# A change to a kernel

A Trainium2 kernel in raw Bass. Each change is traced through the code before it is run; then its result is given, and at the end why.

## The kernel

This version passes the check below. Parts that the changes do not touch are left out, as marked.

~~~python
from contextlib import ExitStack
import numpy as np
import concourse.bass as bass
from concourse import mybir
ALU = mybir.AluOpType
ACT = mybir.ActivationFunctionType
F32 = mybir.dt.float32
F32R = mybir.dt.float32r
F16 = mybir.dt.float16
I32 = mybir.dt.int32
AX_X = mybir.AxisListType.X
P = 128
HEADS, DH = 16, 64
UNITS = 4
HPU = HEADS // UNITS
PPU = HPU // 2
# ... lines 17 to 19 left out
def xattn_ffn_kernel(nc, x, ctx, wq0, wk0, wv0, wo0, bo0, w_gate, w_up, w_down,
                     wq1, wk1, wv1, wo1, bo1, rhs, out):
    B, NQ, D = x.shape
    NK, DC = ctx.shape[1], ctx.shape[2]
    INNER = HEADS * DH
    HID = w_gate.shape[0]
    QT = NQ // P
    KT = D // P
    MT = INNER // P
    HC = HID // P
    HALF = MT // 2
    DCR = DC - P
    TOK = B * NK
    HB = 4
    HG = HB * NK
    GRP = 2 * HG
    NG = TOK // GRP
    SUB = [(0, P), (P, P), (2 * P, HG - 2 * P)]
    VR = (GRP + P - 1) // P
    SUBV = [(t * P, min(P, GRP - t * P)) for t in range(VR)]
# ... lines 40 to 42 left out
    W_UP = 64.0
    Q_DOWN, O_DOWN = DH ** -0.5 / W_UP, 1.0 / W_UP
# ... lines 45 to 48 left out
    with stack:
        def sb(name, shape, dt, where=stack):
            return where.enter_context(nc.sbuf_tensor(name, shape, dt))
# ... lines 52 to 54 left out
        vals_d = [nc.dram_tensor(f"vals_{l}", (2, TOK, INNER), F16).ap() for l in range(2)]
# ... lines 56 to 77 left out
        psum = stack.enter_context(nc.psum_tensor("psum", [P, 8, 512], F32))
        x16 = sb("x16", [P, QT, 2, D], F16)
        xT = [sb(f"xT{i}", [P, QT, 2, KT, P], F16) for i in range(2)]
        kb = [sb(f"kb{g}", [P, 2, 2, HALF, NK], F16) for g in range(2)]
        qT_h = [sb(f"qT_h{i}", [P, PPU, NQ], F16) for i in range(2)]
        qT_l = [sb(f"qT_l{i}", [P, PPU, NQ], F16) for i in range(2)]
        p16 = [sb(f"p16_{i}", [P, QT, 2, HPU, P], F16) for i in range(2)]
        nmr = [sb(f"nmr{i}", [P, QT], F32) for i in (1, 2, 3)]
        SC = psum[:, 0:2, 0:HPU * NK]
        OV = psum[:, 4, :].rearrange("p (a q) -> p a q", q=NQ)
# ... lines 88 to 93 stand in the diff
        raw_16 = raw_f2[:, :].bitcast(F16)
        w16 = [raw_16[:, i * HID:(i + 1) * HID] for i in range(4)]
        r_amax = sb("r_amax", [P, KT], F32, early)
        r_scale = sb("r_scale", [P, KT], F32, early)
# ... lines 98 to 117 stand in the diff
        s_kl = sem("s_kl")
        s_kp = sem("s_kp")
# ... lines 120 to 131 left out
        for l, (wk, wv) in enumerate(((wk0, wv0), (wk1, wv1))):
# ... lines 133 to 161 left out
        s_kv = sem("s_kv")
        s_kvh = sem("s_kvh")
        s_kvf = sem("s_kvf")
        s_sk = [sem(f"s_sk{i}") for i in range(2)]
        s_sv = [sem(f"s_sv{t}") for t in range(VR)]
        HALVES = INNER // 512
        KVL = 2 * MT + VR * HALVES
# ... lines 169 to 174 stand in the diff
                    for m in range(MT):
                        yield l, "k", m, half
                for t in range(VR):
                    for hf in range(HALVES):
                        yield l, "v", t, hf
        def kv_bank(j, kind, a):
            if kind == "k":
                return psum[:, 2 + j % RING, 0:HG]
            return psum[0:SUBV[a][1], 2 + j % RING, 0:512]
# ... lines 184 to 186 left out
        def kv_place(part, kind, a, b):
            if kind == "k":
                return ks[b][:, :, a // HALF, part, a % HALF, :]
            return vs[0:SUBV[a][1], part, a, b * 512:(b + 1) * 512]
# ... lines 191 to 198 left out
        s_q, s_qh, s_ql = sem("s_q"), sem("s_qh"), sem("s_ql")
        s_var = [sem(f"s_var{i}") for i in range(3)]
# ... lines 201 to 206 stand in the diff
        def turned_rows(b, part):
            return xT[home(b)][:, :, part, :, :]
        def batch_of(ap, b):
            return ap[bass.ds(b, 1)].rearrange("o p t d -> (o p) t d")
        def load_keys(sp, g, b, l):
            for a in range(2):
                rows = slice(a * DH, (a + 1) * DH)
                sp.dma_start(kb[g][rows, a].rearrange("p r m k -> p (r m k)"),
                             keys_d[l][rows, b, g].rearrange("p r m k -> p (r m k)")).then_inc(s_kb[g], 16)
        def turn_rows(sp, b, like):
            sp.wait_ge(s_x16l, b)
            if like <= 4:
                after(sp, s_q, UNITS * (like - 1))
            else:
                sp.wait_ge(s_q, UNITS * b)
            sp.dma_start_transpose(xT[home(like)][:, :, :, :, :].rearrange("p t r k q -> p (t r k) q"),
                                   x16[:, :, :, :].rearrange("p t r d -> p (t r d)")).then_inc(s_xd, 16)
        def turn(pe, dst, src):
            for k in range(KT):
                for t in range(QT):
                    last = pe.transpose(dst[:, k, t * P:(t + 1) * P], src[:, t, k * P:(k + 1) * P],
                                        (ident if src.dtype == F32 else ident16)[:, :])
            return last
        def product(pe, o, w, x, halved, **flags):
            if not halved:
                return pe.matmul(o, w, x, **flags)
            for b in range(2):
                last = pe.matmul(o[b * DH:(b + 1) * DH], w[:, b * DH:(b + 1) * DH], x, **flags)
            return last
        def queries(pe, u, l, b, o, halved):
            for a in range(PPU):
                w = slice((u * PPU + a) * P, (u * PPU + a + 1) * P)
                oo = o[:, a, :].rearrange("p (t q) -> p t q", q=P)
                terms = [(ww, part, k) for k in range(KT) for ww, part in
                         ((wq_h[l], 0), (wq_h[l], 1), (wq_l[l], 0))]
                for q, (ww, part, k) in enumerate(terms):
                    last = product(pe, oo, ww[:, k, w], xT[home(b)][:, :, part, k, :], halved, start=(q == 0),
                                   stop=(q == len(terms) - 1))
            last.then_inc(s_q, 1)
        def high(act, dst, src, scale=1.0):
            return act.activation(dst, src, ACT.Copy, scale=scale)
# ... lines 248 to 251 left out
        def cast_rows(act, b):
            act.wait_ge(s_xn, QT * (b + 1))
            after(act, s_xd, 16 * (b - 1))
            high(act, x16[:, :, 0, :], xn).then_inc(s_x16h, 1)
# ... lines 256 to 270 left out
        def shift(dve, k, mv, rs, count):
            dve.wait_ge(s_inv[k], count)
            dve.scalar_tensor_tensor(out=nmr[k][:, :], in0=mv[:, :, 0], scalar=-1.0, in1=rs[:, :],
                                     op0=ALU.mult, op1=ALU.mult).then_inc(s_nmr[k], 1)
        def low_rows(dve, b):
            dve.wait_ge(s_x16h, b)
            low(dve, x16[:, :, 1, :], xn, x16[:, :, 0, :]).then_inc(s_x16l, 1)
        def inverse(pool, k, ve, rs, count):
# ... lines 279 to 285 stand in the diff
        WEIGHTS_AFTER = {(1, 0, 2): 0, (1, 0, 3): 1, (1, 1, 4): 2, (2, 0, 0): 3, (2, 0, 3): 5}
        SPLIT_AT = {(0, 20): 0, (0, 23): 1, (1, 29): 0, (1, 33): 1, (2, 29): 0, (2, 33): 1}
        with nc.Block() as block:
            @block.sync
            def _(sp):
                def load_half(n):
                    for (t0, rows), t in zip(SUB, range(3)):
                        src = ctx_t[n * HG + t0:n * HG + t0 + rows, :]
                        sp.dma_start(cx[n][0:rows, t, 0:DC], src).then_inc(s_cx[n], 16)
                def load_group(g):
                    t1 = (VR - 1) * P
                    src = ctx_t[g * GRP:(g + 1) * GRP, :]
                    sp.dma_start(cg[:, 0:VR - 1, :], src[0:t1, :].rearrange("(t p) c -> p t c", p=P)).then_inc(s_cg, 16)
                    sp.dma_start(cg[0:GRP - t1, VR - 1, :], src[t1:GRP, :]).then_inc(s_cg, 16)
# ... lines 300 to 328 left out
                def store_keys(i, l, half):
                    sp.wait_ge(s_kvf, RING + i * KVT + l * KVL + (half + 1) * MT)
# ... lines 331 to 334 left out
                def store_values(i, l, t):
                    t0, rows = SUBV[t]
                    sp.wait_ge(s_kvf, RING + i * KVT + l * KVL + 2 * MT + (t + 1) * HALVES)
                    for part in range(2):
                        sp.dma_start(vals_d[l][part, i * GRP + t0:i * GRP + t0 + rows, :],
                                     vs[0:rows, part, t, :]).then_inc(s_sv[t], 16)
# ... lines 341 to 368 left out
                for t in range(2, VR):
# ... lines 370 to 374 left out
                load_keys(sp, 1, 0, 0)
                sp.wait_ge(s_xn, QT * 2)
# ... lines 377 to 383 stand in the diff
                for t, value in ((ident, 0.0), (ident16, 0.0), (half_neg, -0.5), (eps, EPS)):
                    pool.memset(t[:, :], value).then_inc(s_z, 1)
# ... lines 386 to 389 left out
                for n in range(2):
                    pool.wait_ge(s_cx[n], 48)
                    for rows, ts in ((P, slice(0, 2)), (SUB[2][1], slice(2, 3))):
                        pool.tensor_copy(cx[n][0:rows, ts, DC:2 * P], cx[n][0:rows, ts, P:DC]).then_inc(s_cxd, 1)
                for done, j in ((0, 6), (3, 7)):
                    _, hi, lo, rows = kv_items[j]
                    pool.wait_ge(s_k[j], 16 * len(kv_items[j][0]))
                    pool.tensor_scalar(kv_raw[j], kv_raw[j], W_UP, None, ALU.mult).then_inc(s_kp, 1)
# ... lines 398 to 400 left out
                    pool.tensor_tensor(lo, kv_raw[j][0:rows, :], hi[0:rows, :], ALU.subtract).then_inc(s_kp, 1)
# ... lines 402 to 419 left out
                def paced(j):
                    pool.wait_ge(s_kvf, RING + j)
# ... lines 422 to 441 left out
            def _(act):
# ... lines 443 to 445 left out
                def split_half(n):
                    at, par = slice(n % 2 * HG, (n % 2 + 1) * HG), n // 2 % 2
                    act.wait_ge(s_ct, 2 * n + 1)
                    act.activation(c0h[par][:, at], psum[:, 0, 0:HG], ACT.Copy).then_inc(s_ch, 1)
# ... lines 450 to 452 left out
                    act.activation(c1[par][0:DCR, at], psum[0:DCR, 1, 0:HG], ACT.Copy).then_inc(s_ch, 1)
# ... lines 454 to 460 left out
                def high_tile(i, j, l, kind, a, b):
                    if kind == "k" and a == 0:
                        after(act, s_sk[b], 16 * (2 * i + l))
                    if kind == "v" and b == 0:
                        after(act, s_sv[a], 32 * (2 * i + l))
                    act.wait_ge(s_kv, i * KVT + j + 1)
                    act.activation(kv_place(0, kind, a, b), kv_source(j, kind, a), ACT.Copy,
                                   scale=O_DOWN).then_inc(s_kvh, 1)
# ... lines 469 to 471 left out
                def qo_high(k):
                    _, hi, lo, scale = qo_items[k]
# ... lines 474 to 480 stand in the diff
                        if i == 0 and j in WEIGHT_AT:
# ... lines 482 to 484 left out
                        if (i, j) in QO_AT:
                            qo_high(QO_AT[i, j])
                        if (i, j) == (NG - 1, 21):
                            act.wait_ge(s_xt, 1)
                            high(act, turned_rows(0, 0),
                                 FIRST.rearrange("p k (t q) -> p t k q", q=P)).then_inc(s_xh, 1)
                        if (i, j) == (NG - 1, 28):
                            act.wait_ge(s_q, 1)
                            high(act, qT_h[0][:, :, :], RG[0], Q_DOWN).then_inc(s_qh, 1)
                        if (i, j) == (NG - 1, 35):
# ... lines 495 to 498 left out
            def _(dve):
                def kv_low(j):
                    _, hi, lo, rows = kv_items[j]
                    dve.wait_ge(s_kh, j + 1)
                    dve.scalar_tensor_tensor(out=lo, in0=kv_raw[j][0:rows, :], scalar=W_UP, in1=hi[0:rows, :],
                                             op0=ALU.mult, op1=ALU.subtract).then_inc(s_kl, 1)
                def split_half(n):
                    at, par = slice(n % 2 * HG, (n % 2 + 1) * HG), n // 2 % 2
                    dve.wait_ge(s_ch, 3 * n + 1)
                    dve.tensor_tensor(c0l[par][:, at], psum[:, 0, 0:HG], c0h[par][:, at],
                                      ALU.subtract).then_inc(s_cl, 1)
                    dve.wait_ge(s_ch, 3 * n + 3)
                    dve.tensor_tensor(c1[par][DCR:P, at], psum[DCR:P, 1, 0:HG], c1t[DCR:P, :],
                                      ALU.subtract).then_inc(s_cl, 1)
                def split_group(g, part):
                    dve.wait_ge(s_cgh, 2 * (g - 1) + part + 1)
# ... lines 515 to 518 left out
                def low_tile(i, j, l, kind, a, b):
                    dve.wait_ge(s_kvh, i * KVT + j + 1)
                    dve.scalar_tensor_tensor(out=kv_place(1, kind, a, b), in0=kv_source(j, kind, a), scalar=O_DOWN,
                                             in1=kv_place(0, kind, a, b), op0=ALU.mult,
                                             op1=ALU.subtract).then_inc(s_kvf, 1)
# ... lines 524 to 526 left out
                def convert(j):
# ... lines 528 to 533 left out
                    if len(turned[j][1]) == KT:
                        o = o.rearrange("p (k t q) -> p k t q", k=KT, q=P)
                        i = i.rearrange("p (t k q) -> p k t q", k=KT, q=P)
                        for k in range(KT):
                            last = dve.tensor_copy(o[:, k], i[:, k])
                    else:
                        last = dve.tensor_copy(o, i)
                    last.then_inc(s_int, 1)
                def qo_low(k):
                    _, hi, lo, scale = qo_items[k]
                    dve.wait_ge(s_wh, k + 1)
                    dve.scalar_tensor_tensor(out=lo, in0=qo_raw[k], scalar=scale,
                                             in1=hi, op0=ALU.mult, op1=ALU.subtract).then_inc(s_wl, 1)
                def scales_of_rhs():
# ... lines 548 to 551 left out
                    dve.tensor_scalar(r_scale[:, :], r_amax[:, :], 1e-12, 1.0 / INT8_MAX, ALU.max,
                                      ALU.mult).then_inc(s_rq, 1)
# ... lines 554 to 557 left out
                    for t in range(KT):
                        dve.tensor_scalar(r_q[:, t, :], rt[:, t, :], r_inv[:, t:t + 1], INT8_MAX, ALU.mult,
                                          ALU.min).then_inc(s_rq, 1)
                def round_rhs():
# ... lines 562 to 564 left out
                    dve.tensor_scalar(r_q, r_q2, MAGIC, None, ALU.subtract).then_inc(s_rq, 1)
                def spread_scale(t):
# ... lines 567 to 570 left out
                    dve.tensor_scalar(r_sp, ident[:, :], 0.0, r_scale[:, t:t + 1], ALU.mult, ALU.add).then_inc(s_rq, 1)
                def place_rhs():
# ... lines 573 to 579 stand in the diff
                        if i == 0 and j in WEIGHT_AT:
                            kv_low(WEIGHT_AT[j])
# ... lines 582 to 605 left out
                        if (i, j) == (3, 18):
                            dve.wait_ge(s_rs, 1)
                            for t in range(QT):
                                dve.tensor_scalar(xn[:, t, :], x_in[:, t, :], mv1[:, t, 0:1], rs1[:, t:t + 1],
                                                  ALU.subtract, ALU.mult).then_inc(s_xn, 1)
# ... lines 611 to 614 left out
                        if (i, j) == (3, 28):
                            dve.wait_ge(s_qh, 1)
                            low_q(dve, 0, RG[0]).then_inc(s_ql, 1)
# ... lines 618 to 626 left out
            def _(pe):
                def turn_half(n):
# ... lines 629 to 631 left out
                    for k in range(2):
                        for (t0, rows), t in zip(SUB, range(3)):
                            last = pe.transpose(psum[:, k, t0:t0 + rows], cx[n % 2][0:rows, t, k * P:(k + 1) * P],
                                                ident[0:rows, 0:rows])
                        last.then_inc(s_ct, 1)
                def first_tiles():
                    h0, l0, h1 = c0h[0][:, 0:HG], c0l[0][:, 0:HG], c1[0][:, 0:HG]
                    for q, (w, r, s_need, need) in enumerate((
# ... lines 640 to 647 left out
                        for j in range(RING):
                            last = pe.matmul(kv_bank(j, "k", j), w[:, j * P:(j + 1) * P], r, start=(q == 0),
                                             stop=(q == 4))
                            if q == 4:
                                last.then_inc(s_kv, 1)
                def tile_product(i, j, l, kind, a, b):
# ... lines 654 to 663 left out
                    pe.wait_ge(s_kvf, i * KVT + j + 1)
                    o = kv_bank(j, kind, a)
                    h0, l0, h1 = c0h[par], c0l[par], c1[par]
                    if kind == "k":
                        w, ts = slice(a * P, (a + 1) * P), slice(b * HG, (b + 1) * HG)
                        terms = [(kf_h[0][l][:, w], h0[:, ts]), (kf_h[0][l][:, w], l0[:, ts]),
                                 (kf_l[0][l][:, w], h0[:, ts]), (kf_h[1][l][:, w], h1[:, ts]),
                                 (kf_l[1][l][:, w], h1[:, ts])]
                    else:
                        w = slice(b * 512, (b + 1) * 512)
                        ts = slice(SUBV[a][0], SUBV[a][0] + SUBV[a][1])
                        terms = [(h0[:, ts], kf_h[2][l][:, w]), (l0[:, ts], kf_h[2][l][:, w]),
                                 (h0[:, ts], kf_l[2][l][:, w]), (h1[:, ts], kf_h[3][l][:, w]),
                                 (h1[:, ts], kf_l[3][l][:, w])]
                    for q, (lhsT, r) in enumerate(terms):
                        last = pe.matmul(o, lhsT, r, start=(q == 0), stop=(q == len(terms) - 1))
                    last.then_inc(s_kv, 1)
                def turn_rhs():
                    pe.wait_ge(s_rr, 16)
                    pe.wait_ge(s_cl, 4)
                    for t in range(KT):
                        for k in range(KT):
                            last = pe.transpose(psum[:, 0, t * D + k * P:t * D + (k + 1) * P],
                                                rhs_raw[:, k * D + t * P:k * D + (t + 1) * P], ident[:, :])
                    last.then_inc(s_rt, 1)
                def turn_back():
                    pe.wait_ge(s_rq, 7)
                    for k in range(KT):
                        for t in range(KT):
                            last = pe.transpose(psum[:, 1, k * D + t * P:k * D + (t + 1) * P],
                                                r_q[:, t, k * P:(k + 1) * P], ident[:, :])
                    last.then_inc(s_rt, 1)
                def turn_scales(t, steps):
                    pe.wait_ge(s_rq, steps)
                    pe.transpose(psum[:, 0, t * P:(t + 1) * P], r_sp, ident[:, :]).then_inc(s_rt, 1)
                pe.sem_inc(s_kvf, RING)
# ... lines 700 to 706 stand in the diff
                            tile_product(i, j, *tile)
                        if i == 0 and j == 3:
# ... lines 709 to 766 left out
        s_pt = [sem(f"s_pt{i}") for i in range(UNITS)]
# ... lines 768 to 777 left out
        mid_rows = mid_d.rearrange("b (t p) d -> b p t d", p=P)
        out_rows = out.rearrange("b (t p) d -> b p t d", p=P)
# ... lines 780 to 785 stand in the diff
        LOW_DVE = (1, 4)
        LOW_POOL = tuple(c for c in range(HC) if c not in LOW_DVE)
        def uses(lay):
            out = []
            for u in range(UNITS):
                if lay[(u + 2) // UNITS] is not None:
# ... lines 792 to 842 left out
        for first, last in LOOPS:
            assert (last - first) % 2 == 0
            assert all(kinds[h] == kinds[first] for h in range(first, last))
        def bodies(eng, body, steps=(2, 2)):
            done = 0
            for (first, last), step in zip(LOOPS, steps):
                for h in range(done, first):
                    body(h, h, *kinds[h])
                with eng.Fori(first, last, step) as h:
                    for i in range(step):
                        body(h + i if i else h, first, *kinds[first])
                done = last
            for h in range(done, NB + 2):
                body(h, h, *kinds[h])
        with nc.Block() as block:
            @block.sync
            def _(sp):
                def load_values(g, at, l):
# ... lines 861 to 866 stand in the diff
                    sp.wait_ge(s_pl, QT * k + t + 1)
                    sp.dma_start_transpose(pT[v][:, :, t * P:(t + 1) * P],
                                           p16[v % 2][:, t, :, :, :].rearrange("p r h k -> p (r h k)")).then_inc(
                                               s_pt[v], 16)
                def turn_second_rows(b):
                    sp.wait_ge(s_x216l, b + 1)
                    after(sp, s_g, HC * b)
                    sp.dma_start_transpose(x2T[:, :, :, :, :].rearrange("p t r k q -> p (t r k) q"),
# ... lines 875 to 888 stand in the diff
                    if lay[-3] == 0:
                        b_mid = h - 3
                    if lay[-2] == 1:
                        b_out = h - 2 - B
                    if lay[-1] is not None:
                        b_res = h - 1 - lay[-1] * B
                    if lay[0] is not None:
                        at_own = (h - lay[0] * B) * NK
                    if lay[2] == 1:
# ... lines 898 to 903 stand in the diff
                            after(sp, s_x1, h - 1)
# ... lines 905 to 907 left out
                        if u == 0 and lay[0] is not None and like > 0:
                            sp.wait_ge(s_s, QT * n)
                            load_keys(sp, 1, h - lay[0] * B, lay[0])
                        if u == 2 and lay[1] is not None:
                            sp.wait_ge(s_s, QT * (n + 2))
                            load_keys(sp, 0, h + 1 - lay[1] * B, lay[1])
                        if turning:
                            turn_probabilities(n + u - 1, (u - 1) % UNITS, 0)
# ... lines 916 to 931 left out
                        if turning:
                            turn_probabilities(n + u - 1, (u - 1) % UNITS, 1)
# ... lines 934 to 941 left out
                        if u == 3 and lay[2] == 0 and like <= 2:
                            turn_rows(sp, h + 2, like + 2)
# ... lines 944 to 949 stand in the diff
                sp.wait_ge(s_ys, 16 * (B + 1))
                sp.wait_ge(s_yo, 16 * B)
            @block.tensor
            def _(pe):
                def scores(k, u, t, k_need, halved):
# ... lines 955 to 959 left out
                    for a in range(PPU):
                        o = SC[:, t, a * 2 * NK:(a + 1) * 2 * NK].rearrange("p (a k) -> p a k", k=NK)
                        ts = slice(t * P, (t + 1) * P)
                        for q, (w, part) in enumerate(((qT_h[i], 0), (qT_h[i], 1), (qT_l[i], 0))):
                            last = product(pe, o, w[:, a, ts], kb[u // 2][:, :, part, u % 2 * PPU + a, :], halved,
                                           start=(q == 0), stop=(q == 2))
                    last.then_inc(s_s, 1)
                def project(k, u, l):
                    pe.wait_ge(s_ol, k + 1)
                    for t in range(QT):
                        for a in range(PPU):
                            ts, m = slice(t * P, (t + 1) * P), u * PPU + a
                            for q, (oo, ww) in enumerate(((oT_h[u % 2], wo_h[l]), (oT_l[u % 2], wo_h[l]),
                                                          (oT_h[u % 2], wo_l[l]))):
                                first = u == 0 and t == 0 and a == 0 and q == 0
                                last = product(pe, OA[:, t, :], oo[:, a, ts], ww[:, m, :], l == 0 or u != 1,
                                               start=first, stop=(u == UNITS - 1 and a == PPU - 1 and q == 2),
                                               skip_group_check=True)
                    if u == UNITS - 1:
                        last.then_inc(s_oa, 1)
                def weigh_values(k, u, v_need, p_need):
# ... lines 981 to 983 left out
                    for a in range(PPU):
                        for q, (part, pp) in enumerate(((0, 0), (0, 1), (1, 0))):
                            for b in range(2):
                                hd = 2 * a + b
                                c = (u % 2 * HPU + hd) * DH
                                last = pe.matmul(OV[b * DH:(b + 1) * DH, a, :], vb[u // 2][:, part, c:c + DH],
                                                 pT[u][0:NK, pp * HPU + hd, :], start=(q == 0), stop=(q == 2))
                    last.then_inc(s_pv, 1)
                def gate_up(c, o):
                    for a, w in ((0, wgT), (1, wuT)):
                        oo = o[:, a, :].rearrange("p (t q) -> p t q", q=P)
                        terms = [(k, part) for k in range(KT) for part in range(2)]
                        for q, (k, part) in enumerate(terms):
                            last = product(pe, oo, w[:, k, c * P:(c + 1) * P], x2T[:, :, part, k, :], True,
                                           start=(q == 0), stop=(q == len(terms) - 1))
                    last.then_inc(s_g, 1)
                def down(t, o):
                    terms = [(c, hh) for c in range(HC) for hh in (hT_h, hT_l)]
                    for q, (c, hh) in enumerate(terms):
                        last = product(pe, o[:, 0, :], hh[:, c, t * P:(t + 1) * P], wdT[:, c, :], True, start=(q == 0),
                                       stop=(q == len(terms) - 1))
                    last.then_inc(s_d, 1)
                def quantised(t, o):
                    for k in range(KT):
# ... lines 1008 to 1013 stand in the diff
                        where, before = plan[use]
                        if before is not None:
                            pe.wait_ge(*released(before[0], h + before[1]))
                        return RG[where]
                    for u in range(UNITS):
                        three, four = lay[(u - 3) // UNITS], lay[-1]
                        if u == 0 and lay[-3] == 0:
                            gate_up(4, bank("gu", 4))
                        if lay[0] is not None:
# ... lines 1023 to 1029 left out
                        if ("q", u) in plan:
# ... lines 1031 to 1034 left out
                            queries(pe, (u + 2) % UNITS, lay[(u + 2) // UNITS], like + (u + 2) // UNITS, bank("q", u), True)
# ... lines 1036 to 1039 left out
                        if lay[0] is not None:
# ... lines 1041 to 1044 left out
                            pe.wait_ge(s_nl, 16 * (h + 2 - B))
                            turn(pe, bank("turned_x", 0), xn).then_inc(s_xt, 1)
# ... lines 1047 to 1052 stand in the diff
                        if four is not None:
                            if u == 0:
# ... lines 1055 to 1057 left out
                            pe.wait_ge(s_qi, h - 1 - B)
                            turn(pe, as_f16(bank("turned_q", 0)), q_i).then_inc(s_qt, 1)
# ... lines 1060 to 1067 stand in the diff
                bodies(pe, body, (1, 2))
            @block.scalar
            def _(act):
                def body(h, like, lay, plan):
                    n = UNITS * h
                    def bank(*use):
                        return RG[plan[use][0]]
# ... lines 1075 to 1080 left out
                    def high_hidden(c, b):
# ... lines 1082 to 1084 left out
                        high(act, hT_h[:, c, :], hf[:, c % 2, :]).then_inc(s_hh, 1)
                    def exponentials(k, i, t):
                        act.wait_ge(s_m, QT * k + t + 1)
                        after(act, s_p, QT * (k - 2) + t + 1)
                        for b in range(HPU):
                            last = act.activation(ex[i][:, t, b, :], SC[:, t, b * NK:(b + 1) * NK], ACT.Exp,
                                                  bias=nmax[i][:, t, b:b + 1], accum_out=den[i][:, t, b:b + 1])
                        last.then_inc(s_e, 1)
                    for u in range(UNITS):
# ... lines 1094 to 1101 left out
                        if u == 3 and lay[-2] == 0:
                            high_hidden(1, h - 2)
# ... lines 1104 to 1109 stand in the diff
                            for t in range(QT):
                                act.activation(q_a[:, t, :], x2[:, t, :], ACT.Copy, scale=linv[:, t:t + 1],
# ... lines 1112 to 1116 left out
                        if lay[(u + 1) // UNITS] is not None:
                            act.wait_ge(s_q, n + u + 2)
                            after(act, s_s, QT * (n + u))
                            high(act, qT_h[(u + 1) % 2][:, :, :], RG[(u + 1) % 2], Q_DOWN).then_inc(s_qh, 1)
                        if u == 1 and lay[1] == 1:
                            act.wait_ge(s_xt, h + 3 - B)
                            high(act, turned_rows(like + 1, 0),
# ... lines 1124 to 1133 left out
                        if u == 0 and lay[-2] == 0:
                            act.wait_ge(s_x2, QT * (h - 1))
                            after(act, s_x2d, 16 * (h - 2))
                            high(act, x216[:, :, 0, :], x2[:, :, :]).then_inc(s_x216h, 1)
# ... lines 1138 to 1159 left out
            def _(dve):
                def body(h, like, lay, plan):
# ... lines 1162 to 1164 left out
                    def sigmoid_gate(c, b):
                        dve.wait_ge(s_th, HC * b + c + 1)
                        dve.scalar_tensor_tensor(out=sg[:, c % 2, :], in0=th[:, c % 2, :], scalar=1.0,
                                                 in1=bank("gu", c)[:, 0, :], op0=ALU.add,
                                                 op1=ALU.mult).then_inc(s_sg, 1)
                    def hidden(c, b):
# ... lines 1171 to 1174 left out
                        elif c >= 2 and c - 2 in LOW_POOL:
                            dve.wait_ge(s_hlp, len(LOW_POOL) * b + LOW_POOL.index(c - 2) + 1)
                        dve.scalar_tensor_tensor(out=hf[:, c % 2, :], in0=o[:, 1, :], scalar=HID_SCALE,
                                                 in1=sg[:, c % 2, :], op0=ALU.mult, op1=ALU.mult).then_inc(s_hf, 1)
# ... lines 1179 to 1181 left out
                    def out_rows(t):
                        dve.wait_ge(s_d, QT * (h - 3) + t + 1)
                        dve.wait_ge(s_yx, h - 2)
                        dve.scalar_tensor_tensor(out=y[:, t, :], in0=bank("down", t)[:, 0, :], scalar=FFN_SCALE,
                                                 in1=y[:, t, :], op0=ALU.mult, op1=ALU.add).then_inc(s_yd, 1)
                    def quantising_scale(g):
                        dve.wait_ge(s_am, g + 1)
                        dve.tensor_scalar(lsc[:, :], (am_n if like == NB + 1 else am)[:, :], 1e-12, 1.0 / INT8_MAX, ALU.max,
                                          ALU.mult).then_inc(s_ls, 1)
# ... lines 1191 to 1199 left out
                    for u in range(UNITS):
# ... lines 1201 to 1220 left out
                        if u == 0 and like == NB + 1:
                            for t in range(QT):
                                dve.tensor_scalar(x2[:, t, :], x1[:, t, :], mv2[:, t, 0:1], None,
                                                  ALU.subtract).then_inc(s_x2, 1)
# ... lines 1225 to 1229 left out
                            dve.tensor_tensor(am_n[:, :], am[:, :], rs2[:, :], ALU.mult).then_inc(s_am, 1)
                            quantising_scale(h - 2 - B)
                            dve.wait_ge(s_li, h - 1 - B)
                            dve.tensor_tensor(step_n[:, :], linv[:, :], rs2[:, :], ALU.mult).then_inc(s_end, 1)
                            dve.wait_ge(s_end, 2)
                            for t in range(QT):
                                dve.tensor_scalar(q_a[:, t, :], x2[:, t, :], step_n[:, t:t + 1], MAGIC, ALU.mult,
# ... lines 1237 to 1239 left out
                        if u == 2 and lay[2] == 0:
                            shift(dve, 0, mv1, rs1, h + 2)
# ... lines 1242 to 1247 stand in the diff
                            sigmoid_gate(5, h - 3)
                        if u == 2 and lay[-2] == 0:
# ... lines 1250 to 1252 left out
                        if lay[(u - 1) // UNITS] is not None:
# ... lines 1254 to 1256 left out
                        if u == 0 and lay[-2] is not None and like <= NB:
# ... lines 1258 to 1260 left out
                        if lay[0] is not None:
# ... lines 1262 to 1264 left out
                        if u == 1 and lay[-2] == 1:
                            dve.wait_ge(s_qa, QT * (h - 1 - B))
                            after(dve, s_qt, h - 2 - B)
                            dve.tensor_scalar(q_i[:, :, :], q_a[:, :, :], MAGIC + INT8_MAX, MAGIC,
                                              ALU.min, ALU.subtract).then_inc(s_qi, 1)
                        if lay[(u + 1) // UNITS] is not None:
                            dve.wait_ge(s_qh, n + u + 2)
                            low_q(dve, (u + 1) % 2, RG[(u + 1) % 2]).then_inc(s_ql, 1)
# ... lines 1273 to 1276 left out
                        if u == 2 and lay[-2] == 1:
                            for t in range(QT):
                                dve.wait_ge(s_a1, QT * (h - 2 - B) + t + 1)
                                dve.scalar_tensor_tensor(out=ya[:, t, :], in0=bank("quant", t)[:, 0, :],
                                                         scalar=lsc[:, t:t + 1], in1=rhs_sb[:, :], op0=ALU.mult,
                                                         op1=ALU.mult).then_inc(s_ya, 1)
                        if u == 1 and lay[1] == 1:
                            dve.wait_ge(s_xh, h + 3 - B)
                            low(dve, turned_rows(like + 1, 1),
                                bank("turned_x", 0).rearrange("p k (t q) -> p t k q", q=P),
                                turned_rows(like + 1, 0)).then_inc(s_xl, 1)
# ... lines 1288 to 1321 left out
                        if u == 3 and lay[-1] is not None:
# ... lines 1323 to 1327 left out
                            dve.scalar_tensor_tensor(out=x1[:, :, :], in0=OA, scalar=O_DOWN, in1=x_res[:, :, :],
                                                     op0=ALU.mult, op1=ALU.add).then_inc(s_x1, 1)
                bodies(dve, body, (1, 2))
            @block.gpsimd
            def _(pool):
                def body(h, like, lay, plan):
                    def low_hidden(c, b):
                        pool.wait_ge(s_hh, HC * b + c + 1)
                        pool.tensor_tensor(hT_l[:, c, :], hf[:, c % 2, :], hT_h[:, c, :],
                                           ALU.subtract).then_inc(s_hlp, 1)
# ... lines 1338 to 1407 left out
~~~

## The check

Each version is built for the chip and then run in the instruction-level simulator with its race detector on. The run must end, and the outputs must be finite and agree with the reference within bounds. A version can fail by a data race, a semaphore race, a deadlock, NaN or inf, wrong values, a read of memory that it has not written, or a refusal by the build. The simulator fills memory that was never written with NaN and refuses most reads of bytes that still belong to an earlier tile.

## Change 1, to the kernel above

~~~diff
--- before.py
+++ after.py
@@ -88,6 +88,10 @@
         OA = psum[:, 5, :].rearrange("p (t d) -> p t d", d=D)
         RG = [psum[:, i, :].rearrange("p (a q) -> p a q", q=NQ) for i in (6, 7, 2, 3)]
         FIRST = psum[:, 0, :].rearrange("p (a q) -> p a q", q=NQ)
+        wv1_h = [sb(f"wv{i}_h1", [P, INNER], F16) for i in range(2)]
+        wv1_l = [sb(f"wv{i}_l1", [P, INNER], F16) for i in range(2)]
+        ct1 = sb("ct1", [P, 3, VR * P], F16)
+        vs = sb("vs", [P, 2, VR, INNER], F16)
         early = ExitStack()
         raw = sb("raw", [P, 2, INNER], F32, early)
         raw_f2 = sb("raw_f", [P, 2 * HID], F32, early)
@@ -98,20 +102,21 @@
         r_inv = sb("r_inv", [P, KT], F32, early)
         r_q, r_q2 = x_in, xn
         r_sp = x_pair[:, 1, 0:P]
-        kf_h = [[sb(f"w{k}{i}_h{l}", [P, INNER], F16, early) for l in range(2)] for k in "kv" for i in range(2)]
-        kf_l = [[sb(f"w{k}{i}_l{l}", [P, INNER], F16, early) for l in range(2)] for k in "kv" for i in range(2)]
+        kf_h = [[sb(f"wk{i}_h{l}", [P, INNER], F16, early) for l in range(2)] for i in range(2)]
+        kf_l = [[sb(f"wk{i}_l{l}", [P, INNER], F16, early) for l in range(2)] for i in range(2)]
+        kf_h += [[sb(f"wv{i}_h0", [P, INNER], F16, early), wv1_h[i]] for i in range(2)]
+        kf_l += [[sb(f"wv{i}_l0", [P, INNER], F16, early), wv1_l[i]] for i in range(2)]
         cx_all = sb("cx", [P, 2 * 3 * 2 * P], F32, early)
         cx = [cx_all[:, i * 6 * P:(i + 1) * 6 * P].rearrange("p (t c) -> p t c", t=3) for i in range(2)]
         cg = cx_all[:, 0:VR * DC].rearrange("p (t c) -> p t c", t=VR)
         cx16 = sb("cx16", [P, 3, VR, P], F16, early)
-        ct = [sb(f"ct{i}", [P, 3, VR * P], F16, early) for i in range(2)]
+        ct = [sb("ct0", [P, 3, VR * P], F16, early), ct1]
         c0h, c0l, c1 = ([ct[i][:, k, :] for i in range(2)] for k in range(3))
         c1t = sb("c1t", [P, HG], F16, early)
         qo_land = sb("qo_land", [P, 2, INNER], F32, early)
         int_land = sb("int_land", [P, 6, HID], I32, early)
         rhs_raw = sb("rhs_raw", [P, KT * D], F32, early)
         ks = [sb(f"ks{i}", [P, HB, 2, 2, HALF, NK], F16, early) for i in range(2)]
-        vs = sb("vs", [P, 2, VR, INNER], F16, early)
         s_z = sem("s_z")
         s_k = [sem(f"s_k{j}") for j in range(8)]
         s_kh = sem("s_kh")
@@ -169,6 +174,13 @@
         KVT = 2 * KVL
         RING = 4
         assert KVT % RING == 0
+        LATE_AT = ((0, 0), (0, 1), (0, 2), (0, 3), (1, 1), (1, 3), (2, 0), (2, 1))
+        LATE = len(LATE_AT)
+        LATE_BASE = NG * KVT - LATE
+        LATE_T = VR - LATE // HALVES
+        def in_first_part(i):
+            tiles = list(kv_tiles())
+            return tiles[:KVT - LATE] if i == NG - 1 else tiles
         def kv_tiles():
             for l in range(2):
                 for half in range(2):
@@ -201,6 +213,7 @@
         s_inv = [sem(f"s_inv{i}") for i in range(3)]
         s_nmr = [sem(f"s_nmr{i}") for i in range(3)]
         s_stgo = [sem(f"s_stgo{i}") for i in range(3)]
+        STORE_LATE = {(0, 3): 1, (1, 1): 2, (2, 1): 3, (2, 3): 4}
         x_src = [x.rearrange("b (t p) d -> b p t d", p=P), mid_d.rearrange("b (t p) d -> b p t d", p=P)]
         def home(b):
             return 1 if b in (1, 3) else 0
@@ -279,7 +292,7 @@
             pool.wait_ge(s_var[k], count)
             pool.tensor_tensor(rs[:, :], ve[:, :], half_neg[:, :], ALU.pow).then_inc(s_inv[k], 1)
         CONVERT_AT = {(1, 16): 0, (1, 20): 1, (1, 42): 2, (1, 46): 3, (2, 16): 4, (2, 20): 5}
-        QO_AT = {(0, 43): 0, (0, 47): 1, (1, 6): 2, (1, 24): 3, (1, 50): 4, (2, 6): 5, (2, 24): 6, (3, 43): 7}
+        QO_AT = {(0, 43): 0, (0, 47): 1, (1, 6): 2, (1, 24): 3, (1, 50): 4, (2, 6): 5, (2, 24): 6, (3, 41): 7}
         QO_LOW_AT = {(i, j + 1): k for (i, j), k in QO_AT.items()}
         WEIGHT_AT = {5: 2, 9: 3, 17: 4, 20: 5}
         INTS_FROM = (KVL + 18, KVL + 23, KVT + 18, KVT + 23, KVT + 43, KVT + 48)
@@ -377,7 +390,7 @@
                 load_rows(2)
                 turn_rows(sp, 1, 1)
                 store_keys(i, 1, 1)
-                for t in range(VR - 1):
+                for t in range(LATE_T):
                     store_values(i, 1, t)
             @block.gpsimd
             def _(pool):
@@ -474,7 +487,7 @@
                     act.wait_ge(s_ro[k], 16)
                     act.activation(hi, qo_raw[k], ACT.Copy, scale=scale).then_inc(s_wh, 1)
                 for i in range(NG):
-                    for j, tile in enumerate(kv_tiles()):
+                    for j, tile in enumerate(in_first_part(i)):
                         high_tile(i, j, *tile)
                         if i == 0 and j == 3:
                             split_half(1)
@@ -573,7 +586,7 @@
                     dve.wait_ge(s_rt, 2)
                     dve.tensor_copy(rhs_q[:, :, :], psum[:, 1, :].rearrange("p (t d) -> p t d", d=D)).then_inc(s_rq, 1)
                 for i in range(NG):
-                    for j, tile in enumerate(kv_tiles()):
+                    for j, tile in enumerate(in_first_part(i)):
                         low_tile(i, j, *tile)
                         if i == 0 and j == 3:
                             split_half(1)
@@ -700,7 +713,7 @@
                 pe.wait_ge(s_z, 6)
                 turn_half(0)
                 for i in range(NG):
-                    for j, tile in enumerate(kv_tiles()):
+                    for j, tile in enumerate(in_first_part(i)):
                         if i == 0 and j == 0:
                             first_tiles()
                         if i > 0 or j >= RING:
@@ -780,6 +793,14 @@
         n_rows = nrm_d.rearrange("b (t p) d -> b p t d", p=P)
         def as_f16(bank):
             return bank[:, 0, :].bitcast(F16).rearrange("p (k q) -> p k q", q=NQ)
+        def late_bank(e):
+            return RG[3 - e % 2].rearrange("p a q -> p (a q)")[0:SUBV[LATE_T + e // HALVES][1], :]
+        def late_place(part, e):
+            a, b = LATE_T + e // HALVES, e % HALVES
+            return vs[0:SUBV[a][1], part, a, b * 512:(b + 1) * 512]
+        def late_tile(h, u):
+            at = (h, u - 1) if u > 0 else (h - 1, UNITS - 1)
+            return LATE_AT.index(at) if at in LATE_AT else None
         FAR = range(-3, 4)
         def layers(h):
             return {d: (h + d) // B if 0 <= h + d < NB else None for d in FAR}
@@ -861,6 +882,12 @@
                     src = vals_d[l].rearrange("r k c -> k r c")[bass.ds(at, NK), :,
                                                                g * 2 * HPU * DH:(g + 1) * 2 * HPU * DH]
                     sp.dma_start(vb[g][:, :, :], src).then_inc(s_vb[g], 16)
+                def store_late_values(t):
+                    t0, rows = SUBV[t]
+                    sp.wait_ge(s_kvf, RING + LATE_BASE + (t - LATE_T + 1) * HALVES)
+                    for part in range(2):
+                        sp.dma_start(vals_d[1][part, (NG - 1) * GRP + t0:(NG - 1) * GRP + t0 + rows, :],
+                                     vs[0:rows, part, t, :]).then_inc(s_sv[t], 16)
                 def turn_probabilities(k, v, t):
                     if t == 0:
                         after(sp, s_pv, k - 3)
@@ -875,14 +902,10 @@
                                            x216[:, :, :, :].rearrange("p t r d -> p (t r d)")).then_inc(s_x2d, 16)
                 sp.sem_inc(s_y, 16)
                 sp.sem_inc(s_ys, 16)
-                t0, rows = SUBV[VR - 1]
-                for part in range(2):
-                    sp.dma_start(vals_d[1][part, (NG - 1) * GRP + t0:(NG - 1) * GRP + t0 + rows, :],
-                                 vs[0:rows, part, VR - 1, :]).then_inc(s_sv[VR - 1], 16)
                 for half in range(2):
                     sp.wait_ge(s_sk[half], 16 * 2 * NG)
                 for t in range(VR):
-                    sp.wait_ge(s_sv[t], 16 * 2 * 2 * NG)
+                    sp.wait_ge(s_sv[t], 16 * 2 * (2 * NG - 1))
                 sp.wait_ge(s_bo, 32)
                 def body(h, like, lay, plan):
                     n = UNITS * h
@@ -898,6 +921,9 @@
                         b_far = h + 2 - B
                     if lay[3] == 0:
                         b_first = h + 3
+                    if like == 4:
+                        for t in range(VR):
+                            sp.wait_ge(s_sv[t], 16 * 2 * 2 * NG)
                     for u in range(UNITS):
                         turning = lay[(u - 1) // UNITS] is not None
                         if u == 0 and lay[-1] is not None:
@@ -944,6 +970,8 @@
                         if u == 2 and lay[-3] == 0:
                             sp.wait_ge(s_yd, QT * (h - 2))
                             sp.dma_start(batch_of(mid_rows, b_mid), y[:, :, :]).then_inc(s_y, 16)
+                        if (like, u) in STORE_LATE:
+                            store_late_values(STORE_LATE[like, u])
                 for h in range(NB + 2):
                     body(h, h, *kinds[h])
                 sp.wait_ge(s_y, 16 * (B + 1))
@@ -1008,6 +1036,17 @@
                         last = product(pe, o[:, 0, :], qiT[:, k, t * P:(t + 1) * P], rhs_q[:, k, :], True,
                                        start=(k == 0), stop=(k == KT - 1))
                     last.then_inc(s_a1, 1)
+                def late_values(e):
+                    if e >= 2:
+                        pe.wait_ge(s_kvf, RING + LATE_BASE + e - 1)
+                    t0, rows = SUBV[LATE_T + e // HALVES]
+                    w = slice(e % HALVES * 512, (e % HALVES + 1) * 512)
+                    h0, l0, h1 = (ct1[:, k, t0:t0 + rows] for k in range(3))
+                    terms = [(h0, wv1_h[0][:, w]), (l0, wv1_h[0][:, w]), (h0, wv1_l[0][:, w]),
+                             (h1, wv1_h[1][:, w]), (h1, wv1_l[1][:, w])]
+                    for q, (rw, ww) in enumerate(terms):
+                        last = pe.matmul(late_bank(e), rw, ww, start=(q == 0), stop=(q == len(terms) - 1))
+                    last.then_inc(s_kv, 1)
                 def body(h, like, lay, plan):
                     n = UNITS * h
                     def bank(*use):
@@ -1047,6 +1086,8 @@
                         if u == 2 and lay[-3] == 0:
                             down(1, bank("down", 1))
                         if u == 2 and lay[-2] == 0:
+                            if like == 2:
+                                pe.wait_ge(s_kvf, RING + LATE_BASE + LATE)
                             gate_up(1, bank("gu", 1))
                         if u == 3 and lay[-2] == 0:
                             gate_up(3, bank("gu", 3))
@@ -1060,8 +1101,12 @@
                         if three is not None:
                             weigh_values(n + u - 3, (u - 3) % UNITS, 16 * (h + (u - 3) // UNITS + 1),
                                          32 * (h + (u - 3) // UNITS + 1))
+                        if (like, u) in LATE_AT:
+                            late_values(LATE_AT.index((like, u)))
                         if u == 1 and lay[-2] == 0:
                             pe.wait_ge(s_x2d, 16 * (h - 1))
+                            if like == 2:
+                                pe.wait_ge(s_kvf, RING + LATE_BASE + LATE - 1)
                             gate_up(0, bank("gu", 0))
                 for j in range(NT):
                     pe.wait_ge(s_wd[j], 16 * len(turned[j][1]))
@@ -1104,6 +1149,12 @@
                         if lay[-1] is not None:
                             act.wait_ge(s_pv, n + u - 3)
                             high(act, oT_h[u % 2][:, :, :], OV).then_inc(s_oh, 1)
+                        if late_tile(like, u) is not None:
+                            e = late_tile(like, u)
+                            if e % HALVES == 0:
+                                act.wait_ge(s_sv[LATE_T + e // HALVES], 16 * 2 * (2 * NG - 1))
+                            act.wait_ge(s_kv, LATE_BASE + e + 1)
+                            high(act, late_place(0, e), late_bank(e), O_DOWN).then_inc(s_kvh, 1)
                         if u == 1 and lay[-2] == 1 and like <= NB:
                             act.wait_ge(s_li, h - 1 - B)
                             after(act, s_qi, h - 2 - B)
@@ -1242,6 +1293,12 @@
                         if lay[-1] is not None:
                             dve.wait_ge(s_oh, n + u - 3)
                             low(dve, oT_l[u % 2][:, :, :], OV, oT_h[u % 2][:, :, :]).then_inc(s_ol, 1)
+                        if late_tile(like, u) is not None:
+                            e = late_tile(like, u)
+                            dve.wait_ge(s_kvh, LATE_BASE + e + 1)
+                            dve.scalar_tensor_tensor(out=late_place(1, e), in0=late_bank(e), scalar=O_DOWN,
+                                                     in1=late_place(0, e), op0=ALU.mult,
+                                                     op1=ALU.subtract).then_inc(s_kvf, 1)
                         if u == 1 and lay[-3] == 0:
                             low_hidden(4, h - 3)
                         if u == 1 and lay[-3] == 0:
~~~

### Trace

1. The hunks in order.
- Allocation: `wv1_h`, `wv1_l`, `ct1` and `vs` go into the outer stack. `kf_h`/`kf_l` are rebuilt, `ct` becomes `[ct0, ct1]`, and the early `vs` is gone.
- Constants: `LATE_AT` (8 places), `LATE`, `LATE_BASE`, `LATE_T`, `in_first_part`, `STORE_LATE`.
- `QO_AT`: key (3,43) becomes (3,41).
- First block: the sync tail stores `range(LATE_T)`; ACT, DVE and PE loops use `in_first_part(i)`.
- Helpers: `late_bank` (RG[3]/RG[2]), `late_place`, `late_tile`.
- Second block, sync: `store_late_values`; the opening store is dropped; the `s_sv` waits become `2*NG-1`; a full wait is added at `like == 4`; `STORE_LATE` calls are added.
- Second block, PE: `late_values`, plus waits on `s_kvf` before `gate_up(0)` and `gate_up(1)` at like 2.
- Second block, ACT and DVE: the high and low halves of each late tile, touching `s_kv`, `s_kvh`, `s_kvf`.

2. Numbers. The constants fit NK = 77: HG = 308, GRP = 616, VR = 5, last SUBV (512, 104). INNER = 1024 gives MT = 8 and HALVES = 2, so KVL = 16 + 10 = 26 and KVT = 52. `QO_AT` and `(3, 18)` beside `(NG - 1, 21)` fit NG = 4, hence B = 32. LATE_BASE = 208 - 8 = 200; LATE_T = 5 - 4 = 1. Within layer 1, values are yielded last in order (t, hf), so the cut tiles j = 44..51 are t = 1..4 with both halves. `late_place` gives a = 1 + e//2, b = e%2: the same order.

3. Weights. Does index 2 or 3 still mean the same matrix? `kf_h` has two K entries, then `[wv0_h0, wv1_h[0]]` and `[wv1_h0, wv1_h[1]]`. So `kf_h[2][1]` is `wv1_h[0]` and `kf_h[3][1]` is `wv1_h[1]`; the low lists match. The tensor names `wv0_h1`, `wv1_h1`, `wv0_h0`, `wv1_h0` are distinct. The five terms of `late_values` repeat the "v" branch of `tile_product` term by term. The writers in the first block go through `kf_h`/`kf_l`, hence the same bytes.

4. Context. The late tiles belong to group 3, and parity 3 % 2 = 1 means `ct[1]` = `ct1`. `c0h`, `c0l`, `c1` are planes 0, 1, 2, and `late_values` unpacks k = 0, 1, 2 in that order. The `par` line of `tile_product` is left out, but `split_half` uses `n // 2 % 2`, the group's parity. No later group overwrites `ct1`. Its columns t0..t0+rows end at 616 of 640.

5. First-block counts. PE, ACT and DVE each process 156 + 44 = 200 tiles, so `s_kv` = `s_kvh` = 200 and `s_kvf` = 204. Is anything keyed to (3, j >= 44)? The printed keys are 18, 21, 28, 35, 41, and `QO_LOW_AT` becomes (3,42), inside the loop. With the old 43, the low half would have sat at 44 and vanished, so the move is needed. `store_keys(i, 1, 1)` waits 4 + 156 + 26 + 16 = 202 <= 204. `store_values(3, 1, 0)` waits 4 + 156 + 26 + 16 + 2 = 204, which is reached. `INTS_FROM` peaks at 100. Other `paced` arguments are left out.

6. `s_sv` counts. Each (i, l, t) store adds 32. For t = 1..4 seven stores precede, making 224 = 16*2*7, which is the new opening wait. For t = 0 the total is 256; could the eighth store's increments stand in for the seventh's? `high_tile` waits `32 * (2*i + l)` = 224 before rewriting `vs` at i = 3, l = 1, so the seventh is complete before the eighth is issued. At like 4 the wait is 256 for all t. The two 16s are met in full, as the Trainium skill's DMA page requires for landed data.

7. DRAM order. Layer-1 values of group 3 are read only by a layer-1 `load_values`, near h = B = 32. Sync runs its bodies unrolled (`for h in range(NB + 2)`), so the like 4 wait executes at h = 4, ahead of those loads on the issuing queue.

8. Bank reuse among late tiles. e = 0, 2, 4, 6 take RG[3] = bank 3; odd e take RG[2] = bank 2. Before e = 2 PE waits `s_kvf` >= 204 + 1 = 205, the value after e = 0's DVE half. Before e = 7 it is 210, the value after e = 5. DVE reads after ACT because it waits `s_kvh` 200 + e + 1, so its increment covers both readers.

9. First use of banks 3 and 2 at e = 0, 1 carries no wait. The last ring tiles there are j = 41 and j = 40, while PE's last wait in block one (156 + 43 + 1 = 200) covers only tiles through j = 39. The end of the first `nc.Block()` remains to order them. The passing code's opening DMA of `vs[0:rows, part, VR - 1, :]` had no `s_kvf` wait in view although DVE had just written it, and it passed the race detector. The block boundary therefore orders DVE's completed work before the next block, which covers these reads too.

10. Other users of banks 2 and 3 before (2,2). The query results ACT reads are in `RG[(u + 1) % 2]`, banks 6 and 7. Scores use 0 and 1, OV 4, OA 5. FFN starts with `lay[-2] == 0`, first at h = 2; `turned_x`, `turned_q` and `quant` need layer 1. So the first outside users are `gate_up(0)` at (2,1) and `gate_up(1)` at (2,2). The former waits 4 + 200 + 7 = 211 (e = 0..6 done, bank 3 free), the latter 212. This is safe if gu 0 maps to RG[3]; the plan's assignment is left out. The reversed form `3 - e % 2` puts e = 6 on RG[3], consistent with that mapping, but no printed line proves it.

11. Consumers' schedule. ACT/DVE at (h,u) take the tile of the previous unit: e = 0 at (0,1), e = 3 at (1,0), e = 4 at (1,2), e = 5 at (2,0), e = 6 at (2,1), e = 7 at (2,2). All eight are hit once. A `Fori` body cannot contain h <= 2, since `lay[-3]` is None there and `kinds` must be equal throughout a loop.

12. Cycle at (2,1) and (2,2)? PE at (2,2) stops before `gate_up(1)` until DVE finishes e = 7. ACT reaches e = 7 after `s_pv` >= 8 + 2 - 3 = 7, and PE's `weigh_values(6)` at (2,1) supplies that. e = 7's own matmuls are issued at (2,1), before `gate_up(0)`. DVE's gate work for u == 2, `lay[-2] == 0` stands partly before its late tile, where it needs only `gate_up(0)`, issued at (2,1), and partly after it. On PE the `lay[0]` sections precede `gate_up(1)`. ACT lines 1094 to 1101 are left out; the printed lines there show `high_hidden(1)` only at u = 3. No cycle is visible.

13. Stores. (0,3): t = 1 waits 206, reached at DVE (0,2). (1,1): 208, reached at (1,0). (2,1): 210, reached at (2,0). (2,3): 212, reached at (2,2). Each wait is on work of an earlier unit. Overwrite of `vs`: ACT waits `s_sv[1 + e//2]` >= 224 on even e; odd e follows on ACT for the same t. DVE follows through `s_kvh`. `vs` lies in the outer stack, so no second-block tensor overlaps it.

14. Legality. Matmul output is at most 128 partitions by 512 fp32, one bank. Flags start/stop are per tile, in a bank with no other open group. ACT and DVE have one PSUM input each and write fp16 to SBUF, which the Trainium skill's PSUM page allows (its narrow-write rule concerns PSUM outputs). The scale `O_DOWN` matches `high_tile`.

15. Space. The early phase keeps its total, since the moved bytes merely changed stack. The second phase grows by 8192 + 3840 + 20480 = 32512 bytes per partition. Its tensors stand in omitted lines, so a total cannot be formed. The same omission hides whether a second-phase tensor lies over `ks`, whose stores sync awaits first.

16. Weighing. Counts, banks, operands and order all agree in the printed lines. The riskiest new access is `gate_up(0)`/`gate_up(1)` writing banks 2 and 3 after the late tiles, closed by `pe.wait_ge(s_kvf, RING + LATE_BASE + LATE - 1)` and its twin given the mapping of step 10. Remaining doubt is in space and in that plan. The forecast is a pass.

Verdict before the run: it passes the check (chance of passing: 77 in 100).

### Result

The version passed the check. It also gave the right result on a Trainium2 chip.

## Why change 1 passed

A near version read memory that it had not written, or went out of bounds:

~~~text
RuntimeError: Attempt to read data for sbuf tensor wo_l1 (id: 17) accessed memory that's uninitialized
~~~

From that version to this one:

~~~diff
--- before.py
+++ after.py
@@ -293,5 +293,5 @@
             pool.tensor_tensor(rs[:, :], ve[:, :], half_neg[:, :], ALU.pow).then_inc(s_inv[k], 1)
         CONVERT_AT = {(1, 16): 0, (1, 20): 1, (1, 42): 2, (1, 46): 3, (2, 16): 4, (2, 20): 5}
-        QO_AT = {(0, 43): 0, (0, 47): 1, (1, 6): 2, (1, 24): 3, (1, 50): 4, (2, 6): 5, (2, 24): 6, (3, 43): 7}
+        QO_AT = {(0, 43): 0, (0, 47): 1, (1, 6): 2, (1, 24): 3, (1, 50): 4, (2, 6): 5, (2, 24): 6, (3, 41): 7}
         QO_LOW_AT = {(i, j + 1): k for (i, j), k in QO_AT.items()}
         WEIGHT_AT = {5: 2, 9: 3, 17: 4, 20: 5}
~~~

`in_first_part` ends group 3 at `tiles[:KVT - LATE]`, 52 - 8 = 44 tiles, so j runs 0 to 43. The Q/O weight conversions are keyed to this loop: the high half in `QO_AT`, the DVE low half one trip later through `QO_LOW_AT = {(i, j + 1): k ...}`. With `(3, 43): 7` ACT would still cast the high half on the last trip, but the DVE key (3, 44) would match no trip. `qo_low(7)` would be dropped together with its `s_wl` increment, and the low weight is never written. The waits on `s_wl` are not printed; the message shows that the read was reached, so no wait stopped it first.

The new line `(3, 41): 7` puts the low half at (3, 42), inside the loop. The near version differs only in that key, and its message names `wo_l1` as uninitialized. That is the operand `project` reads as `wo_l[l]` for layer 1. The list `qo_items` is not printed, so that item 7's `lo` is `wo_l1` follows from the message and the one-line difference. The deciding rule comes from the code (a keyed action needs its trip to exist) and the message (unwritten bytes are refused).

In the kernel before the change, all 52 trips protected the key 43. The late tiles hold by the `s_kvf` waits: 205 to 210 between reuses, then 211 and 212 before `gate_up(0)` and `gate_up(1)`.

The trace in hindsight. The forecast was right. Step 5 decided it: it cut group 3 at 44 trips, found that old key 43 puts the low half at 44, where it "would have sat at 44 and vanished", and closed it with key 42. Steps 8 and 13 closed the tile reuse and the stores. One detail is false: step 7 puts the layer-1 reads of group 3 near h = B = 32. With 8 batches to a group (616 / 77), group 3 holds batches 24 to 31, and `at_own = (h - lay[0] * B) * NK` reaches them near h = 32 + 24 = 56; layer 1 as a whole begins near 32. The wait at like 4 precedes both, so the step's conclusion stands. Step 9 inferred the block boundary's ordering from the passing kernel. Step 10 rested on an unprinted plan for banks 2 and 3, step 12 on unprinted ACT lines, and step 15 on unprinted sizes. The run settles these for this version: no race, no cycle, and space enough. The final step named the bank handover as riskiest, although the near failure lay in the weight key.

To carry over. When a change shortens a loop whose trips trigger other work by index, list every key, derived keys such as j + 1 included, and check that each still falls within the last trip. A key that matches no trip drops its write, and here the fault showed as an uninitialized read, not as a deadlock.
